# A change to a kernel

A Trainium2 kernel in raw Bass. Each change is traced through the code before it is run; then its result is given, and at the end why.

## The inputs

From the reference program:

~~~python
kernel_name = 'mk_perceiver_d1_seqx_r4_7f30c4'
~~~

The reference program's inputs, by name, type and shape:

~~~text
x: float32 [16, 64, 256]
ctx_1024: float32 [16, 1024, 256]
L0_xattn_cos: float32 [1024, 32]
L0_xattn_sin: float32 [1024, 32]
L0_xattn_ln_lat_g: float32 [256]
L0_xattn_ln_lat_b: float32 [256]
L0_xattn_ln_ctx_g: float32 [256]
L0_xattn_ln_ctx_b: float32 [256]
L0_xattn_Wq: float32 [256, 1024]
L0_xattn_Wkv: float32 [256, 2048]
L0_xattn_Wo: float32 [1024, 256]
L0_xattn_bo: float32 [256]
L0_attn_Wqkv: float32 [768, 256]
L0_attn_bqkv: float32 [768]
L0_attn_Wout: float32 [256, 256]
L0_attn_bout: float32 [256]
L0_attn_proj: float32 [16, 16, 64]
L0_ffn_Wg: float32 [256, 8]
L0_ffn_W1: float32 [8, 256, 1024]
L0_ffn_b1: float32 [8, 1024]
L0_ffn_W2: float32 [8, 1024, 256]
L0_ffn_b2: float32 [8, 256]
~~~

## The kernel

This version passes the check below. Parts that the changes do not touch are left out, as marked.

~~~python
from contextlib import ExitStack
import numpy as np
import concourse.bass as bass
from concourse import mybir
F32 = mybir.dt.float32
F32R = mybir.dt.float32r
U32 = mybir.dt.uint32
I32 = mybir.dt.int32
ALU = mybir.AluOpType
ACT = mybir.ActivationFunctionType
P = 128
B, N, D = 16, 64, 256
S = 1024
# ... lines 14 to 16 left out
KC = D // P
PAIRS = H // 2
ST = S // P
TOK = B * N
TT = TOK // P
# ... lines 22 to 26 left out
LOW, HIGH = float(np.exp(-CLIP)), float(np.exp(CLIP))
F = 1024
FT = F // P
E = 8
# ... lines 31 to 36 stand in the diff
APAIRS = AH // 2
WB, XB = 3, 3
def build(nc, x, ctx_1024, cos, sin, lat_g, lat_b, ctx_g, ctx_b, Wq, Wkv, Wo, bo, Wqkv, bqkv, Wout, bout, proj,
          Wg, W1, b1, W2, b2, out):
    with ExitStack() as ctx:
        def sem(name):
            return ctx.enter_context(nc.semaphore(name))
        def sb(name, shape, dt=F32, scope=ctx):
            return scope.enter_context(nc.sbuf_tensor(name, shape, dt))
        ident = sb("ident", [P, P])
        consts = sb("consts", [P, 8])
        vecs = sb("vecs", [P, 4, KC])
        bias = sb("bias", [P, 2, PAIRS])
# ... lines 50 to 64 left out
        ones = sb("ones", [P, P])
        iota = sb("iota", [P, GT])
        before = sb("before", [P, TT + 1, E])
        numbers = sb("numbers", [P, 1])
        wg = sb("wg", [P, KC, E])
# ... lines 70 to 106 left out
        lin = ctx.enter_context(ExitStack())
# ... lines 108 to 111 left out
        xfT = sb("xfT", [P, 2, D], F32, lin)
# ... lines 113 to 118 left out
        xn_all = sb("xn_all", [P, TOPK, TT, D + 2], F32, lin)
# ... lines 120 to 122 left out
        xsT = sb("xsT", [P, 2, KC, ROWS], F32, lin)
        wqkvT = sb("wqkvT", [P, KC, 3 * D], F32, lin)
        woutT = sb("woutT", [P, 2, D], F32, lin)
        feat_q = sb("feat_q", [P, 2, 4, 2, P], F32, lin)
        wo = sb("wo", [P, PAIRS, D], F32, lin)
        feat_k = sb("feat_k", [P, 2, 4, 2, P], F32, lin)
        am = sb("am", [P, 2, 2, APAIRS, N], F32, lin)
# ... lines 130 to 135 stand in the diff
        top_f = sb("top_f", [P, TT, 2], F32, lin)
# ... lines 137 to 143 stand in the diff
        of_slot = sb("of_slot", [P, TT, E], F32, lin)
        slot_of = sb("slot_of", [P, TT, TOPK, E], F32, lin)
        n_over = sb("n_over", [P, E, TOK // ROWS], F32, lin)
        n_upto = sb("n_upto", [P, E, E], F32, lin)
        group_in = sb("group_in", [P, GT, E], F32, lin)
        group_v = sb("group_v", [P, GT, E], F32, lin)
        group_r = sb("group_r", [P, GT], F32, lin)
        group_at = sb("group_at", [P, GT], I32, lin)
        group_cmp = sb("group_cmp", [P, GT, E], F32, lin)
        group_f = sb("group_f", [P, GT], F32, lin)
        group_expert = sb("group_expert", [P, GT], I32, lin)
        result_no = sb("result_no", [P, 2], U32, lin)
        w2_all = sb("w2_all", [P, E, FT, D], F32, lin)
        b2_all = sb("b2_all", [P, E, D], F32, lin)
        w1_two = sb("w1_two", [P, WB - 1, KC, F], F32, lin)
        w1 = [w1_two[:, 0], w1_two[:, 1], wo[:].rearrange("p (k a) d -> p k (a d)", k=KC)]
        xs = sb("xs", [P, XB, D + 2], F32, lin)
        gb2 = sb("gb2", [P, 2, D], F32, lin)
        ys = sb("ys", [P, 2, D], F32, lin)
        x_slots = nc.dram_tensor("x_slots", [E * TOK + ROWS, D + 2], F32, kind="Internal").ap()
        acc = nc.dram_tensor("acc", [TOK + ROWS, D], F32, kind="Internal").ap()
        bank = ctx.enter_context(nc.psum_tensor("bank", [P, 8, 512], F32))
        flat = bank[:].rearrange("p a b -> p (a b)")
        psK, psS = flat[:, 0:1024], flat[:, 1024:2048]
        psZ, psT, psZT, psO = bank[:, 4], bank[:, 5], bank[:, 6], bank[:, 7]
        heads = bank[:, 2:4].rearrange("p h (t n) -> p h t n", n=N)
        pr_by_head = pr[:].rearrange("p (t h n) -> p h t n", h=2, n=N)
        x_ld, wq_ld, wk_ld, wv_ld, wo_ld, cs_ld, vec_ld = (sem(n) for n in ("x_ld", "wq_ld", "wk_ld", "wv_ld", "wo_ld", "cs_ld", "vec_ld"))
        ctx_ld = [sem(f"ctx_ld{i}") for i in range(2)]
        vec2_ld, wout_ld, wqkv_ld, misc_ld, b2_ld, proj_ld = (sem(n) for n in ("vec2_ld", "wout_ld", "wqkv_ld", "misc_ld", "b2_ld", "proj_ld"))
        w1_ld = [sem(f"w1_ld{i}") for i in range(WB)]
        xs_ld = [sem(f"xs_ld{i}") for i in range(XB)]
# ... lines 176 to 182 stand in the diff
        lw_ps, lw_done, vec2_ps, vec2_done = sem("lw_ps"), sem("lw_done"), sem("vec2_ps"), sem("vec2_done")
        l_bn, l_stats, l_var, l_rstd, xn_done = ([sem(f"{n}{c}") for c in range(2)] for n in ("l_bn", "l_stats", "l_var", "l_rstd", "xn_done"))
        xnT_ps, xnT_done, v_ps, v_done, qk_ps, qk_done = (sem(n) for n in ("xnT_ps", "xnT_done", "v_ps", "v_done", "qk_ps", "qk_done"))
        f_ps, f_done, am_ps, am_done, c_ps, rec_done, att_done = (sem(n) for n in ("f_ps", "f_done", "am_ps", "am_done", "c_ps", "rec_done", "att_done"))
        b1_done = sem("b1_done")
        den_done, attT_ps, attT_done, w_ps, x1b_done, x2_done = (sem(n) for n in ("den_done", "attT_ps", "attT_done", "w_ps", "x1b_done", "x2_done"))
        xfT_ps, xfT_done, logit_ps, logit_done = (sem(n) for n in ("xfT_ps", "xfT_done", "logit_ps", "logit_done"))
        top_done, gap_done, gap_exp, gate_done = (sem(n) for n in ("top_done", "gap_done", "gap_exp", "gate_done"))
        pick_done, row_done, upto_done = sem("pick_done"), sem("row_done"), sem("upto_done")
        xs_ps, xsT_done, h_ps, relu_done, e_ps, gb2_done, ys_done = (
# ... lines 193 to 208 left out
        y_ps, y_done, out_st, bo_ld, x2_ld, xbo_done = (sem(n) for n in ("y_ps", "y_done", "out_st", "bo_ld", "x2_ld", "xbo_done"))
# ... lines 210 to 214 left out
        def expert_of(eng, g):
            return eng.value_load(group_expert[0:1, g:g + 1], min_val=0, max_val=E - 1)
        def place(j):
# ... lines 218 to 223 stand in the diff
            return bank[:, 6 + c if g == PAIRS - 1 else 2 - 2 * (g % 2) + c, :]
        block = ctx.enter_context(nc.Block())
        @block.sync
        def _(sp):
# ... lines 228 to 272 left out
            for j in range(STEPS):
# ... lines 274 to 281 left out
                if j == STEPS - 7:
# ... lines 283 to 286 left out
                    sp.dma_start(bout_all[:], bout.partition_broadcast(P)).then_inc(bo_ld, 16)
                    sp.dma_start(wqkv_raw, Wqkv.rearrange("(r p) c -> p r c", p=P)).then_inc(wqkv_ld, 16)
            sp.wait_ge(o_ps, STEPS)
            def second_weights(e):
                sp.dma_start(w2_all[:, e:e + 2], W2[e:e + 2].rearrange("e (f p) d -> p e f d", p=P)).then_inc(w2_ld, 16)
            def accumulate_from(t):
                sp.wait_ge(x2_done, t + 1)
                sp.dma_start(acc[t * P:(t + 1) * P, :], raw[:, 0, t]).then_inc(acc_st, 16)
                if t == 0:
# ... lines 296 to 306 stand in the diff
            def rows_in(g):
# ... lines 308 to 325 stand in the diff
                    first_weights(g + WB)
            sp.wait_ge(ys_st, 16 * GROUPS)
            sp.dma_start(out.rearrange("b n d -> (b n) d"), acc[0:TOK, :]).then_inc(out_st, 16)
            sp.wait_ge(out_st, 16)
        @block.gpsimd
        def _(pool):
            pool.memset(ident[:], 1.0).then_inc(ident_done, 1)
            pool.wait_ge(ident_done, 1)
            pool.affine_select(out=ident[:], in_=ident[:], compare_op=ALU.is_equal, fill=0.0, base=0,
# ... lines 335 to 396 left out
            def output_bias(t):
                if t == 0:
                    pool.wait_ge(bo_ld, 32)
                pool.wait_ge(xn_done[0], t + 1)
                pool.tensor_tensor(raw[:, 0, t], raw[:, 0, t], bout_all[:], ALU.add).then_inc(x1b_done, 1)
            def scatter(t):
# ... lines 403 to 429 stand in the diff
            act.copy(vecs[:].rearrange("p v k -> p (v k)"), psZ[:, 0:4 * KC]).then_inc(vec_done, 1)
            for f, tab in enumerate((ctab, stab)):
                act.wait_ge(tab_ps, f + 1)
                act.copy(tab[:], (psK, psS)[f]).then_inc(tab_done, 1)
            act.wait_ge(vec_done, 1)
            for t in range(TT):
                act.wait_ge(latT_ps, t + 1)
                for k in range(KC):
                    last = act.activation(latT[:, k, t * P:(t + 1) * P], (psZT if t % 2 else psO)[:, k * P:(k + 1) * P], ACT.Identity,
                                          bias=vecs[:, 1, k:k + 1], scale=vecs[:, 0, k:k + 1])
# ... lines 440 to 511 left out
            def keys_queries(t):
                act.wait_ge(qk_ps, t + 1)
                for r in range(4):
                    last = act.activation(qkT[:, t % 2, r], bank[:, 7, r * P:(r + 1) * P], ACT.Identity, bias=vecs2[:, E * FT + r:E * FT + r + 1])
                last.then_inc(qk_done, 1)
            def features(t):
                act.wait_ge(f_ps, t + 1)
                for x_, to in enumerate((feat_q, feat_k)):
# ... lines 520 to 563 stand in the diff
                dve.memset(consts[:, c:c + 1], v)
            dve.memset(x_hi[:, :, :, D:D + 2].bitcast(F32), 1.0)
            dve.memset(rz[:], 0.0).then_inc(consts_done, 1)
            dve.wait_ge(cs_ld, 32)
            for f in range(2):
                for r in range(4):
                    o = crep[:, f, :, r * HALF:(r + 1) * HALF]
                    last = dve.tensor_scalar(o, cs_raw[:, f], -1.0 if f == 1 and r % 2 == 1 else 1.0, None, ALU.mult)
# ... lines 572 to 661 left out
            def normalise(c, t):
                dve.wait_ge(l_rstd[c], t + 1)
                dve.wait_ge(l_stats[c], t + 1)
                if c == 0 and t >= 2:
                    dve.wait_ge(xnT_ps, t - 1)
                for to in (xn_all[:, 0, t, 0:D], xn_all[:, 1, t, 0:D]) if c else (xn[:, t % 2],):
                    dve.tensor_scalar(to, raw[:, 0, t], mom[:, c, t, 0:1], rsd[:, c, t:t + 1], ALU.subtract, ALU.mult).then_inc(xn_done[c], 1)
# ... lines 669 to 673 left out
            def values(t):
                if t == 0:
                    dve.wait_ge(misc_ld, 32)
                    dve.wait_ge(vbd_ones, 2)
                dve.wait_ge(v_ps, t + 1)
                for b in range(2):
                    rows, at = slice(b * N, (b + 1) * N), b * (AD + 1)
                    last = dve.tensor_tensor(vbd[rows, t % 2, :, at:at + AD], bank[rows, 6, 0:D].rearrange("p (h d) -> p h d", h=AH),
                                             v_bias[rows, :].rearrange("p (h d) -> p h d", h=AH), ALU.add)
                last.then_inc(v_done, 1)
            def masked(t):
                dve.wait_ge(am_ps, t + 1)
                for h in range(2):
                    dve.tensor_tensor(am[:, t % 2, h], bank[:, h].rearrange("p (g c) -> p g c", g=APAIRS),
                                      mask[:].unsqueeze(1).to_broadcast([P, APAIRS, N]), ALU.mult).then_inc(am_done, 1)
            def result(t):
                i = t % 2
                dve.wait_ge(c_ps, t + 1)
                cv = bank[:, 2, 0:APAIRS * 2 * (AD + 1)].rearrange("p (g b d) -> p g b d", g=APAIRS, b=2)
                dve.tensor_scalar(rec[:, i, 0], cv[:, :, :, AD], 1e-6, None, ALU.add).then_inc(den_done, 1)
                dve.wait_ge(den_done, t + 1)
                dve.reciprocal(rec[:, i, 1], rec[:, i, 0]).then_inc(rec_done, 1)
                dve.wait_ge(rec_done, t + 1)
                if t >= 2:
                    dve.wait_ge(attT_ps, t - 1)
                dve.tensor_tensor(att[:, i].rearrange("p b (g d) -> p g b d", g=APAIRS), cv[:, :, :, 0:AD],
                                  rec[:, i, 1].unsqueeze(3).to_broadcast([P, APAIRS, 2, AD]), ALU.mult).then_inc(att_done, 1)
            def residual(t):
                dve.wait_ge(w_ps, t + 1)
                dve.wait_ge(x1b_done, t + 1)
                dve.tensor_tensor(raw[:, 0, t], bank[:, 6, 0:D], raw[:, 0, t], ALU.add).then_inc(x2_done, 1)
                dve.wait_ge(x2_done, t + 1)
# ... lines 706 to 712 stand in the diff
                dve.tensor_tensor(gate[:, 0, t:t + 1], top[:, t, 1:2], top[:, t, 0:1], ALU.subtract).then_inc(gap_done, 1)
                dve.max_index(top_at[:, t], top[:, t], logit[:, t]).then_inc(top_done, 1)
                dve.wait_ge(top_done, 3 * t + 2)
                dve.tensor_copy(top_f[:, t], top_at[:, t, 0:2]).then_inc(top_done, 1)
                dve.wait_ge(top_done, 3 * t + 3)
                for k in range(TOPK):
                    dve.tensor_scalar(pick[:, k, t], iota[:, 0:E], top_f[:, t, k:k + 1], None, ALU.is_equal).then_inc(pick_done, 1)
# ... lines 720 to 722 left out
                if t >= 1:
                    dve.wait_ge(prefix_done, t)
                dve.tensor_tensor(before[:, t + 1], before[:, t], picked[:, t], ALU.add).then_inc(prefix_done, 1)
            def gates(t):
                dve.wait_ge(gap_exp, t + 1)
                dve.tensor_scalar(gate[:, 0, t:t + 1], gate[:, 1, t:t + 1], 1.0, None, ALU.add).then_inc(gate_done, 1)
                dve.wait_ge(gate_done, 2 * t + 1)
                dve.reciprocal(xn_all[:, 0, t, D + 1:D + 2], gate[:, 0, t:t + 1]).then_inc(gate_done, 1)
# ... lines 731 to 738 stand in the diff
                dve.tensor_tensor(slot_of[:, t], pick[:, :, t], of_slot[:, t].unsqueeze(1).to_broadcast([P, TOPK, E]), ALU.mult).then_inc(slot_step, 1)
                dve.wait_ge(slot_step, 3 * t + 2)
                dve.tensor_reduce(slot_f[:, :, t], slot_of[:, t], mybir.AxisListType.X, ALU.add).then_inc(slot_step, 1)
                dve.wait_ge(slot_step, 3 * t + 3)
                dve.tensor_copy(slot[:, :, t], slot_f[:, :, t]).then_inc(slot_done, 1)
            def constants():
# ... lines 745 to 748 left out
                dve.wait_ge(mask_done, 4)
                dve.wait_ge(lin_consts, 1)
                dve.tensor_tensor(upto[:], iota[:, 0:E].unsqueeze(2).to_broadcast([P, E, E]), iota[:, 0:E].unsqueeze(1).to_broadcast([P, E, E]),
# ... lines 752 to 757 stand in the diff
            for j in range(STEPS):
                step(j)
                if STEPS - 5 <= j <= STEPS - 2:
                    dve.wait_ge(bo_ld, 32)
                    dve.wait_ge(x2_ld, 16)
                    for t in range(2 * (j - STEPS + 5), 2 * (j - STEPS + 6)):
                        dve.tensor_tensor(raw[:, 0, t], raw[:, 0, t], bo_all[:], ALU.add).then_inc(xbo_done, 1)
            dve.wait_ge(xbo_done, TT)
            projected(0)
            normalise(0, 0)
# ... lines 768 to 831 stand in the diff
                dve.tensor_copy(result_no[:, g % 2:g % 2 + 1], xs[:, g % XB, D:D + 1]).then_inc(no_done, 1)
            def second_bias(g):
                if g == 0:
                    dve.wait_ge(b2_ld, 16)
                e = expert_of(dve, g)
                dve.tensor_scalar(gb2[:, g % 2], b2_all[:, bass.ds(e, 1)].rearrange("p o d -> p (o d)"), xs[:, g % XB, D + 1:D + 2], None, ALU.mult).then_inc(gb2_done, 1)
# ... lines 838 to 847 stand in the diff
                    rows_turned(g + 1)
                weighted_rows(g)
        @block.tensor
        def _(pe):
            pe.wait_ge(ident_done, 2)
            pe.wait_ge(vec_ld, 64)
            pe.transpose(psZ[:, 0:4 * KC], vec_rows[:], ident[0:4 * KC, 0:4 * KC]).then_inc(vec_ps, 1)
# ... lines 855 to 1008 left out
                if j == STEPS:
                    turn(0)
            def keys_queries(t):
# ... lines 1012 to 1019 stand in the diff
                last.then_inc(qk_ps, 1)
            def values(t):
                if t == 1:
# ... lines 1023 to 1030 stand in the diff
            def features(t):
                if t == 0:
                    pe.wait_ge(vec2_done, 1)
                    pe.wait_ge(y_done, 2)
# ... lines 1035 to 1037 left out
                pe.wait_ge(qk_done, t + 1)
# ... lines 1039 to 1043 left out
            def products(t):
                pe.wait_ge(f_done, 2 * (t + 1))
                for g in range(APAIRS):
                    for b in range(2):
                        for h in range(2):
                            rows, cols = slice(h * AM, (h + 1) * AM), slice(b * N, (b + 1) * N)
                            last = pe.matmul(bank[cols, h, g * N:(g + 1) * N], feat_k[rows, t % 2, g % 4, g // 4, cols], feat_q[rows, t % 2, g % 4, g // 4, cols],
                                             start=True, stop=True)
                last.then_inc(am_ps, 1)
            def weighted(t):
                w = 2 * (AD + 1)
                pe.wait_ge(v_done, t + 1)
                pe.wait_ge(am_done, 2 * (t + 1))
                for g in range(APAIRS):
                    for h in range(2):
                        last = pe.matmul(bank[h * N:(h + 1) * N, 2, g * w:(g + 1) * w], am[:, t % 2, h, g], vbd[:, t % 2, 2 * g + h], start=True, stop=True)
                last.then_inc(c_ps, 1)
            def turn_att(t):
                pe.wait_ge(att_done, t + 1)
                for b in range(2):
                    last = pe.transpose(bank[:, 5, b * P:(b + 1) * P], att[:, t % 2, b], ident[:])
                last.then_inc(attT_ps, 1)
            def project(t):
                pe.wait_ge(attT_done, t + 1)
# ... lines 1068 to 1074 stand in the diff
                last.then_inc(w_ps, 1)
# ... lines 1076 to 1164 stand in the diff
_OUTS = [((16, 64, 256), 'float32')]
def kernel(**inputs):
    import numpy as _np
# ... lines 1168 to 1183 left out
~~~

## The check

Each version is built for the chip and then run in the instruction-level simulator with its race detector on. The run must end, and the outputs must be finite and agree with the reference within bounds. A version can fail by a data race, a semaphore race, a deadlock, NaN or inf, wrong values, a read of memory that it has not written, or a refusal by the build. The simulator fills memory that was never written with NaN and refuses most reads of bytes that still belong to an earlier tile.

## Change 1, to the kernel above

~~~diff
--- before.py
+++ after.py
@@ -31,6 +31,9 @@
 TOPK = 2
 ROWS = P
 GROUPS = (TOPK * TOK + E * (ROWS - 1)) // ROWS
+EARLY_TILES = 5
+EARLY = -(-(TOPK * EARLY_TILES * P - E * (ROWS - 1)) // ROWS)
+LATE = GROUPS - EARLY
 GT = GROUPS + 1
 AH, AD, AM = 16, 16, 64
 CH = TOK // 2
@@ -130,6 +133,7 @@
         b1_now = sb("b1_now", [P, 2, FT], F32, lin)
         upto = sb("upto", [P, E, E], F32, lin)
         group_steps = sb("group_steps", [P, TOK // ROWS], F32, lin)
+        group_full = sb("group_full", [P, TOK // ROWS], F32, lin)
         logit = sb("logit", [P, TT, E], F32, lin)
         top = sb("top", [P, TT, 8], F32, lin)
         top_at = sb("top_at", [P, TT, 8], U32, lin)
@@ -137,7 +141,7 @@
         gate = sb("gate", [P, 4, TT], F32, lin)
         pick = sb("pick", [P, 2, TT, E], F32, lin)
         picked = sb("picked", [P, TT, E], F32, lin)
-        n_exp = sb("n_exp", [P, 3, E], F32, lin)
+        n_exp = sb("n_exp", [P, 6, E], F32, lin)
         slot_f = sb("slot_f", [P, TOPK, TT], F32, lin)
         slot = sb("slot", [P, TOPK, TT], I32, lin)
         slot_0 = sb("slot_0", [P, E], F32, lin)
@@ -176,7 +180,7 @@
         w2_ld, acc_st, ys_st = sem("w2_ld"), sem("acc_st"), sem("ys_st")
         fill_done, fill_st, scattered, prefix_done, rank_ps, count_done, slot_done, group_done, chosen = (
             sem(n) for n in ("fill_done", "fill_st", "scattered", "prefix_done", "rank_ps", "count_done", "slot_done", "group_done", "chosen"))
-        slot_step, total_ps = sem("slot_step"), sem("total_ps")
+        slot_step, early_ps, total_ps = sem("slot_step"), sem("early_ps"), sem("total_ps")
         no_done = sem("no_done")
         lin_consts, feat_w_zero, mask_done = sem("lin_consts"), sem("feat_w_zero"), sem("mask_done")
         vbd_zero, vbd_ones = sem("vbd_zero"), sem("vbd_ones")
@@ -218,6 +222,8 @@
             return (j // PAIRS) % 2, j % PAIRS
         def hT(g, f):
             return raw[:, 1, g % 2 * 4 + f // 2, f % 2 * ROWS:(f % 2 + 1) * ROWS]
+        def h_bank(g, f):
+            return bank[:, (0, 1, 3)[(g * FT // 2 + f // 2) % 3], f % 2 * ROWS:(f % 2 + 1) * ROWS]
         def y_bank(t):
             return bank[:, (2, 3)[t] if t < 2 else 4, 0:D]
         def q_bank(g, c):
@@ -296,11 +302,10 @@
                     sp.dma_start(acc[TOK:, :], raw[:, 0, t]).then_inc(acc_st, 16)
             for e in range(0, E, 2):
                 second_weights(e)
-            for t in range(TT):
+            for t in range(TT - 2):
                 accumulate_from(t)
-                if t == TT - 3:
-                    sp.wait_ge(y_ps, TT)
-                    sp.dma_start(b2_all[:], b2.partition_broadcast(P)).then_inc(b2_ld, 16)
+            sp.wait_ge(y_ps, TT)
+            sp.dma_start(b2_all[:], b2.partition_broadcast(P)).then_inc(b2_ld, 16)
             def first_weights(g):
                 e = expert_of(sp, g)
                 sp.dma_start(w1[g % WB], W1[bass.ds(e, 1)].rearrange("o (k p) f -> p (o k) f", p=P)).then_inc(w1_ld[g % WB], 16)
@@ -308,18 +313,23 @@
                 at = sp.value_load(group_at[0:1, g:g + 1], min_val=0, max_val=E * TOK)
                 sp.dma_start(xs[:, g % XB], x_slots[bass.ds(at, ROWS), :]).then_inc(xs_ld[g % XB], 16)
             sp.wait_ge(group_done, 1)
-            first_weights(0)
-            first_weights(1)
+            for g in range(EARLY):
+                first_weights(g)
             sp.wait_ge(group_done, 2)
+            sp.wait_ge(scattered, 16 * TOPK * EARLY_TILES)
+            for g in range(EARLY):
+                rows_in(g)
+            for t in range(TT - 2, TT):
+                accumulate_from(t)
+            sp.wait_ge(group_done, 3)
+            sp.wait_ge(h_ps, FT // 2)
+            first_weights(EARLY)
+            sp.wait_ge(group_done, 4)
             sp.wait_ge(scattered, 16 * TOPK * TT)
-            rows_in(0)
-            rows_in(1)
-            first_weights(2)
-            for g in range(GROUPS):
+            for g in range(1, GROUPS):
                 if g + 2 < GROUPS:
-                    if g >= 1:
-                        sp.wait_ge(ys_done, g)
-                        sp.wait_ge(no_done, g)
+                    sp.wait_ge(ys_done, g)
+                    sp.wait_ge(no_done, g)
                     rows_in(g + 2)
                 if g + WB < GROUPS:
                     sp.wait_ge(h_ps, FT // 2 * (g + 1))
@@ -403,27 +413,34 @@
                 if t == 0:
                     pool.wait_ge(fill_st, 16 * (STEPS + 1))
                 pool.wait_ge(slot_done, t + 1)
+                if t == EARLY_TILES:
+                    for g in range(EARLY):
+                        pool.wait_ge(xs_ld[g], 16)
                 for k in range(TOPK):
                     pool.indirect_dma_start(x_slots, bass.IndirectOffsetOnAxis(ap=slot[:, k, t:t + 1], axis=0), xn_all[:, k, t], None).then_inc(scattered, 16)
             moment_scale(0, 0)
             output_bias(0)
             moment_scale(0, 1)
-            for s in range(TT + 3):
-                if 0 <= s - 3:
-                    scatter(s - 3)
-                if 0 <= s - 1 < TT:
+            for s in range(TT + 1):
+                if 0 <= s - 1:
                     moment_scale(1, s - 1)
+                if 0 <= s - 2:
+                    scatter(s - 2)
                 if s + 2 < TT:
                     moment_scale(0, s + 2)
                 if s + 1 < TT:
                     output_bias(s + 1)
-            pool.wait_ge(acc_st, 16 * (TT + 1))
-            for g in range(GROUPS):
+            def add_rows(g):
                 pool.wait_ge(ys_done, g + 1)
                 if g >= 1:
                     pool.wait_ge(ys_st, 16 * g)
                 pool.indirect_dma_start(acc, bass.IndirectOffsetOnAxis(ap=result_no[:, g % 2:g % 2 + 1], axis=0), ys[:, g % 2], None,
                                         compute_op=ALU.add).then_inc(ys_st, 16)
+            pool.wait_ge(acc_st, 16 * (TT + 1))
+            add_rows(0)
+            scatter(TT - 1)
+            for g in range(1, GROUPS):
+                add_rows(g)
         @block.scalar
         def _(act):
             act.wait_ge(vec_ps, 1)
@@ -520,44 +537,58 @@
                     act.activation(to[:, t % 2], bank[:, 0:4, x_ * 2 * P:(x_ + 1) * 2 * P].rearrange("p r (b c) -> p r b c", b=2), ACT.Relu).then_inc(f_done, 1)
             def attention_turned(t):
                 act.wait_ge(attT_ps, t + 1)
+                if t:
+                    act.wait_ge(xfT_ps, t)
                 act.copy(attT[:, t % 2].rearrange("p b c -> p (b c)"), bank[:, 5, 0:D]).then_inc(attT_done, 1)
             def input_turned(t):
                 act.wait_ge(xfT_ps, t + 1)
-                act.copy(xfT[:, t % 2], bank[:, 5, 0:D]).then_inc(xfT_done, 1)
+                act.copy(xfT[:, t % 2], bank[:, 5, D:2 * D]).then_inc(xfT_done, 1)
             def gap_turned(t):
                 act.wait_ge(gap_done, t + 1)
                 act.activation(gate[:, 1, t:t + 1], gate[:, 0, t:t + 1], ACT.Exp).then_inc(gap_exp, 1)
-            for s in range(TT + 3):
-                if s < TT:
-                    keys_queries(s)
-                if 0 <= s - 3:
-                    gap_turned(s - 3)
-                if 0 <= s - 1 < TT:
+            for s in range(TT):
+                keys_queries(s)
+                if 0 <= s - 1:
                     attention_turned(s - 1)
-                if s < TT:
-                    features(s)
-                if 0 <= s - 2 < TT:
+                if 0 <= s - 2:
                     input_turned(s - 2)
+                    gap_turned(s - 2)
+                features(s)
                 if s + 1 < TT:
                     turned(s + 1)
             def bias_of(g):
                 e = expert_of(act, g)
                 act.copy(b1_now[:, g % 2], vecs2[:, bass.ds(e * FT, FT)]).then_inc(b1_done, 1)
+            def hidden(g, first, end):
+                if first == 0:
+                    act.wait_ge(b1_done, g + 1)
+                    if g >= 2:
+                        act.wait_ge(e_ps, g - 1)
+                for f in range(first, end):
+                    if f % 2 == 0:
+                        act.wait_ge(h_ps, FT // 2 * g + f // 2 + 1)
+                    act.activation(hT(g, f), h_bank(g, f), ACT.Relu, bias=b1_now[:, g % 2, f:f + 1]).then_inc(relu_done, 1)
+            attention_turned(TT - 1)
+            input_turned(TT - 2)
             act.wait_ge(group_done, 1)
             bias_of(0)
-            for g in range(GROUPS):
+            gap_turned(TT - 2)
+            hidden(0, 0, FT // 2)
+            hidden(0, FT // 2, FT)
+            bias_of(1)
+            input_turned(TT - 1)
+            hidden(1, 0, FT // 2)
+            gap_turned(TT - 1)
+            hidden(1, FT // 2, FT)
+            act.wait_ge(relu_done, FT)
+            bias_of(2)
+            for g in range(2, GROUPS):
                 if g + 1 < GROUPS:
-                    if g >= 1:
-                        act.wait_ge(relu_done, FT * g)
+                    if g == EARLY - 1:
+                        act.wait_ge(group_done, 3)
+                    act.wait_ge(relu_done, FT * g)
                     bias_of(g + 1)
-                act.wait_ge(b1_done, g + 1)
-                if g >= 2:
-                    act.wait_ge(e_ps, g - 1)
-                for f in range(FT):
-                    if f % 2 == 0:
-                        act.wait_ge(h_ps, FT // 2 * g + f // 2 + 1)
-                    act.activation(hT(g, f), bank[:, f // 2, f % 2 * ROWS:(f % 2 + 1) * ROWS], ACT.Relu,
-                                   bias=b1_now[:, g % 2, f:f + 1]).then_inc(relu_done, 1)
+                hidden(g, 0, FT)
         @block.vector
         def _(dve):
             for c, v in ((2, -0.5), (3, EPS)):
@@ -706,7 +737,7 @@
                 moments(1, t)
             def gating(t):
                 dve.wait_ge(logit_ps, t + 1)
-                dve.tensor_copy(logit[:, t], bank[:, 6, 0:E]).then_inc(logit_done, 1)
+                dve.tensor_copy(logit[:, t], bank[:, 7, 0:E]).then_inc(logit_done, 1)
                 dve.wait_ge(logit_done, t + 1)
                 dve.max(top[:, t], logit[:, t]).then_inc(top_done, 1)
                 dve.wait_ge(top_done, 3 * t + 1)
@@ -731,8 +762,7 @@
                 dve.wait_ge(gate_done, 2 * t + 2)
                 dve.tensor_tensor(xn_all[:, 1, t, D + 1:D + 2], gate[:, 1, t:t + 1], xn_all[:, 0, t, D + 1:D + 2], ALU.mult).then_inc(row_done, 1)
             def slots(t):
-                if t < TT - 1:
-                    gates(t)
+                gates(t)
                 dve.wait_ge(rank_ps, t + 1)
                 dve.tensor_tensor(of_slot[:, t], bank[:, 7, 0:E], slot_0[:], ALU.add).then_inc(slot_step, 1)
                 dve.wait_ge(slot_step, 3 * t + 1)
@@ -752,6 +782,7 @@
                                   ALU.is_ge).then_inc(upto_done, 1)
                 dve.tensor_scalar(slot_0[:], iota[:, 0:E], float(TOK), -1.0, ALU.mult, ALU.add)
                 dve.tensor_scalar(group_steps[:], iota[:, 0:TOK // ROWS], float(ROWS), None, ALU.mult)
+                dve.tensor_scalar(group_full[:], iota[:, 0:TOK // ROWS], float(ROWS), float(ROWS), ALU.mult, ALU.add)
                 for k in range(TOPK):
                     dve.scalar_tensor_tensor(out=xn_all[:, k, :, D], in0=iota[:, 0:TT], scalar=float(P), in1=numbers[:].to_broadcast([P, TT]),
                                              op0=ALU.mult, op1=ALU.add)
@@ -768,64 +799,77 @@
             step(STEPS)
             projected(1)
             constants()
-            for s in range(TT + 3):
-                if 0 <= s - 1 < TT:
+            def group_experts(rows_of, thresholds, op, first, n, done, early=None):
+                k = TOK // ROWS
+                ranks = iota[:, 0:n].unsqueeze(2).to_broadcast([P, n, E])
+                dve.tensor_tensor(n_over[:], rows_of.unsqueeze(2).to_broadcast([P, E, k]), thresholds[:].unsqueeze(1).to_broadcast([P, E, k]),
+                                  op).then_inc(count_done, 1)
+                dve.wait_ge(count_done, done + 1)
+                dve.tensor_reduce(n_exp[:, 0], n_over[:], mybir.AxisListType.X, ALU.add).then_inc(count_done, 1)
+                dve.wait_ge(count_done, done + 2)
+                if early is not None:
+                    dve.tensor_tensor(n_exp[:, 0], n_exp[:, 0], early, ALU.add).then_inc(count_done, 1)
+                    done += 1
+                    dve.wait_ge(count_done, done + 2)
+                dve.tensor_tensor(n_upto[:], n_exp[:, 0].unsqueeze(1).to_broadcast([P, E, E]), upto[:], ALU.mult).then_inc(count_done, 1)
+                dve.wait_ge(count_done, done + 3)
+                dve.tensor_reduce(n_exp[:, 1], n_upto[:], mybir.AxisListType.X, ALU.add).then_inc(count_done, 1)
+                dve.wait_ge(count_done, done + 4)
+                dve.tensor_tensor(group_cmp[:, 0:n], ranks, n_exp[:, 1].unsqueeze(1).to_broadcast([P, n, E]), ALU.is_ge).then_inc(count_done, 1)
+                dve.tensor_tensor(n_exp[:, 2], n_exp[:, 1], n_exp[:, 0], ALU.subtract).then_inc(count_done, 1)
+                dve.wait_ge(count_done, done + 5)
+                dve.tensor_reduce(group_f[:, 0:n], group_cmp[:, 0:n], mybir.AxisListType.X, ALU.add).then_inc(count_done, 1)
+                dve.wait_ge(count_done, done + 7)
+                dve.tensor_scalar(group_expert[:, first:first + n], group_f[:, 0:n], float(E - 1), None, ALU.min).then_inc(group_done, 1)
+            def group_rows(first, n, done, early=None):
+                ranks = iota[:, 0:n].unsqueeze(2).to_broadcast([P, n, E])
+                dve.tensor_tensor(group_in[:, 0:n], ranks, n_exp[:, 2].unsqueeze(1).to_broadcast([P, n, E]), ALU.is_ge).then_inc(count_done, 1)
+                dve.wait_ge(count_done, done + 1)
+                dve.tensor_tensor(group_in[:, 0:n], group_in[:, 0:n], group_cmp[:, 0:n], ALU.subtract).then_inc(count_done, 1)
+                if early is not None:
+                    dve.tensor_tensor(n_exp[:, 2], n_exp[:, 2], early, ALU.add).then_inc(count_done, 1)
+                    done += 1
+                    dve.wait_ge(count_done, done + 2)
+                dve.scalar_tensor_tensor(out=n_exp[:, 3], in0=n_exp[:, 2], scalar=-float(ROWS), in1=slot_0[:], op0=ALU.mult, op1=ALU.add).then_inc(count_done, 1)
+                dve.tensor_scalar(group_r[:, 0:n], iota[:, 0:n], float(ROWS), 1.0 - E * TOK, ALU.mult, ALU.add).then_inc(count_done, 1)
+                dve.wait_ge(count_done, done + 4)
+                dve.tensor_tensor(group_v[:, 0:n], group_r[:, 0:n].unsqueeze(2).to_broadcast([P, n, E]),
+                                  n_exp[:, 3].unsqueeze(1).to_broadcast([P, n, E]), ALU.add).then_inc(count_done, 1)
+                dve.wait_ge(count_done, done + 5)
+                dve.tensor_tensor(group_v[:, 0:n], group_v[:, 0:n], group_in[:, 0:n], ALU.mult).then_inc(count_done, 1)
+                dve.wait_ge(count_done, done + 6)
+                dve.tensor_reduce(group_r[:, 0:n], group_v[:, 0:n], mybir.AxisListType.X, ALU.add).then_inc(count_done, 1)
+                dve.wait_ge(count_done, done + 7)
+                dve.tensor_scalar(group_at[:, first:first + n], group_r[:, 0:n], float(E * TOK), None, ALU.add).then_inc(group_done, 1)
+            def early_groups():
+                dve.wait_ge(early_ps, 1)
+                group_experts(bank[:, 4, 0:E], group_full, ALU.is_ge, 0, EARLY, 0)
+                group_rows(0, EARLY, 7)
+                dve.tensor_scalar(n_exp[:, 4], n_exp[:, 1], float(EARLY), None, ALU.min).then_inc(count_done, 1)
+                dve.wait_ge(count_done, 15)
+                dve.scalar_tensor_tensor(out=n_exp[:, 5], in0=n_exp[:, 2], scalar=float(EARLY), in1=n_exp[:, 4], op0=ALU.min, op1=ALU.subtract).then_inc(count_done, 1)
+            for s in range(TT):
+                if 0 <= s - 1:
                     result(s - 1)
-                if 0 <= s - 3:
-                    gating(s - 3)
-                if s < TT:
-                    values(s)
-                if 0 <= s - 3 < TT - 1:
-                    slots(s - 3)
-                if 0 <= s - 1 < TT:
+                values(s)
+                if 0 <= s - 2:
+                    gating(s - 2)
+                if 0 <= s - 1:
                     residual(s - 1)
+                if 0 <= s - 2:
+                    slots(s - 2)
                 if s + 1 < TT:
                     normalise(0, s + 1)
-                if s < TT:
-                    masked(s)
-                if 0 <= s - 1 < TT:
+                masked(s)
+                if s == EARLY_TILES + 1:
+                    early_groups()
+                if 0 <= s - 1:
                     normalise(1, s - 1)
                 if s + 2 < TT:
                     projected(s + 2)
-            dve.wait_ge(top_done, 3 * TT)
-            dve.wait_ge(total_ps, 1)
-            rows_of = bank[:, 3, 0:E]
-            n = TOK // ROWS
-            dve.tensor_tensor(n_over[:], rows_of.unsqueeze(2).to_broadcast([P, E, n]), group_steps[:].unsqueeze(1).to_broadcast([P, E, n]),
-                              ALU.is_gt).then_inc(count_done, 1)
-            dve.wait_ge(count_done, 1)
-            dve.tensor_reduce(n_exp[:, 0], n_over[:], mybir.AxisListType.X, ALU.add).then_inc(count_done, 1)
-            dve.wait_ge(count_done, 2)
-            dve.tensor_tensor(n_upto[:], n_exp[:, 0].unsqueeze(1).to_broadcast([P, E, E]), upto[:], ALU.mult).then_inc(count_done, 1)
-            dve.wait_ge(count_done, 3)
-            dve.tensor_reduce(n_exp[:, 1], n_upto[:], mybir.AxisListType.X, ALU.add).then_inc(count_done, 1)
-            dve.wait_ge(count_done, 4)
-            ranks = iota[:].unsqueeze(2).to_broadcast([P, GT, E])
-            dve.tensor_tensor(group_cmp[:], ranks, n_exp[:, 1].unsqueeze(1).to_broadcast([P, GT, E]), ALU.is_ge).then_inc(count_done, 1)
-            dve.tensor_tensor(n_exp[:, 2], n_exp[:, 1], n_exp[:, 0], ALU.subtract).then_inc(count_done, 1)
-            dve.wait_ge(count_done, 5)
-            dve.tensor_reduce(group_f[:], group_cmp[:], mybir.AxisListType.X, ALU.add).then_inc(count_done, 1)
-            dve.wait_ge(count_done, 7)
-            dve.tensor_scalar(group_expert[:], group_f[:], float(E - 1), None, ALU.min).then_inc(group_done, 1)
-            gates(TT - 1)
-            slots(TT - 1)
-            dve.tensor_tensor(group_in[:], ranks, n_exp[:, 2].unsqueeze(1).to_broadcast([P, GT, E]), ALU.is_ge).then_inc(count_done, 1)
-            dve.wait_ge(count_done, 8)
-            dve.tensor_tensor(group_in[:], group_in[:], group_cmp[:], ALU.subtract).then_inc(count_done, 1)
-            dve.scalar_tensor_tensor(out=n_exp[:, 2], in0=n_exp[:, 2], scalar=-float(ROWS), in1=slot_0[:], op0=ALU.mult, op1=ALU.add).then_inc(count_done, 1)
-            dve.tensor_scalar(group_r[:], iota[:], float(ROWS), 1.0 - E * TOK, ALU.mult, ALU.add).then_inc(count_done, 1)
-            dve.wait_ge(count_done, 11)
-            dve.tensor_tensor(group_v[:], group_r[:].unsqueeze(2).to_broadcast([P, GT, E]), n_exp[:, 2].unsqueeze(1).to_broadcast([P, GT, E]),
-                              ALU.add).then_inc(count_done, 1)
-            dve.wait_ge(count_done, 12)
-            dve.tensor_tensor(group_v[:], group_v[:], group_in[:], ALU.mult).then_inc(count_done, 1)
-            dve.wait_ge(count_done, 13)
-            dve.tensor_reduce(group_r[:], group_v[:], mybir.AxisListType.X, ALU.add).then_inc(count_done, 1)
-            dve.wait_ge(count_done, 14)
-            dve.tensor_scalar(group_at[:], group_r[:], float(E * TOK), None, ALU.add).then_inc(group_done, 1)
             def rows_turned(g):
                 dve.wait_ge(xs_ps, g + 1)
-                dve.tensor_copy(xsT[:, g % 2], bank[:, 6 + g % 2, 0:D].rearrange("p (k c) -> p k c", k=KC)).then_inc(xsT_done, 1)
+                dve.tensor_copy(xsT[:, g % 2], bank[:, 2, 0:D].rearrange("p (k c) -> p k c", k=KC)).then_inc(xsT_done, 1)
             def numbers_of(g):
                 if g >= 2:
                     dve.wait_ge(ys_st, 16 * (g - 1))
@@ -838,10 +882,32 @@
             def weighted_rows(g):
                 dve.wait_ge(gb2_done, g + 1)
                 dve.wait_ge(e_ps, g + 1)
-                dve.scalar_tensor_tensor(out=ys[:, g % 2], in0=bank[:, 4 + g % 2, 0:D], scalar=xs[:, g % XB, D + 1:D + 2], in1=gb2[:, g % 2],
+                dve.scalar_tensor_tensor(out=ys[:, g % 2], in0=bank[:, 4, 0:D], scalar=xs[:, g % XB, D + 1:D + 2], in1=gb2[:, g % 2],
                                          op0=ALU.mult, op1=ALU.add).then_inc(ys_done, 1)
+            result(TT - 1)
             rows_turned(0)
-            for g in range(GROUPS):
+            gating(TT - 2)
+            residual(TT - 1)
+            slots(TT - 2)
+            normalise(1, TT - 1)
+            second_bias(0)
+            numbers_of(0)
+            rows_turned(1)
+            weighted_rows(0)
+            gating(TT - 1)
+            second_bias(1)
+            numbers_of(1)
+            rows_turned(2)
+            slots(TT - 1)
+            dve.wait_ge(total_ps, 1)
+            group_experts(bank[:, 7, E:2 * E], group_steps, ALU.is_gt, EARLY, LATE, 16, n_exp[:, 5])
+            group_rows(EARLY, LATE, 24, n_exp[:, 5])
+            weighted_rows(1)
+            second_bias(2)
+            numbers_of(2)
+            weighted_rows(2)
+            rows_turned(3)
+            for g in range(3, GROUPS):
                 second_bias(g)
                 numbers_of(g)
                 if g + 1 < GROUPS:
@@ -1012,8 +1078,8 @@
                 pe.wait_ge(xnT_done, t + 1)
                 if t == 0:
                     pe.wait_ge(o_done, STEPS)
-                if t >= 4:
-                    pe.wait_ge(slot_step, 3 * (t - 4) + 1)
+                if t >= 3:
+                    pe.wait_ge(slot_step, 3 * (t - 3) + 1)
                 for r in range(4):
                     for k in range(KC):
                         last = pe.matmul(bank[:, 7, r * P:(r + 1) * P], wqkvT[:, k, r * P:(r + 1) * P], xnT[:, t % 2, k], start=(k == 0), stop=(k == KC - 1))
@@ -1023,8 +1089,6 @@
                     pe.wait_ge(v_done, 1)
                 if t >= 2:
                     pe.wait_ge(x2_done, t - 1)
-                if t >= 3:
-                    pe.wait_ge(logit_done, t - 2)
                 for k in range(KC):
                     last = pe.matmul(bank[:, 6, 0:D], xnT[:, t % 2, k], wqkvT[:, k, 2 * D:3 * D], start=(k == 0), stop=(k == KC - 1))
                 last.then_inc(v_ps, 1)
@@ -1068,7 +1132,7 @@
                 if t < TT - 1:
                     pe.wait_ge(v_done, t + 2)
                 else:
-                    pe.wait_ge(logit_done, t - 1)
+                    pe.wait_ge(x2_done, t)
                 for h in range(2):
                     for b in range(2):
                         last = pe.matmul(bank[b * N:(b + 1) * N, 6, 0:D], attT[:, t % 2, b, h * N:(h + 1) * N], woutT[:, h], start=(h == 0), stop=(h == 1))
@@ -1076,89 +1140,110 @@
             def turn_input(t):
                 pe.wait_ge(xn_done[1], 2 * t + 1)
                 for k in range(KC):
-                    last = pe.transpose(bank[:, 5, k * P:(k + 1) * P], xn_all[:, 0, t, k * P:(k + 1) * P], ident[:])
+                    last = pe.transpose(bank[:, 5, D + k * P:D + (k + 1) * P], xn_all[:, 0, t, k * P:(k + 1) * P], ident[:])
                 last.then_inc(xfT_ps, 1)
             def logits(t):
                 pe.wait_ge(xfT_done, t + 1)
-                if t < TT - 1:
-                    pe.wait_ge(x2_done, t + 2)
-                else:
-                    pe.wait_ge(logit_done, t)
+                if t + 2 < TT:
+                    pe.wait_ge(qk_done, t + 3)
+                if t:
+                    pe.wait_ge(slot_step, 3 * (t - 1) + 1)
                 for k in range(KC):
-                    last = pe.matmul(bank[:, 6, 0:E], xfT[:, t % 2, k * P:(k + 1) * P], wg[:, k], start=(k == 0), stop=(k == KC - 1))
+                    last = pe.matmul(bank[:, 7, 0:E], xfT[:, t % 2, k * P:(k + 1) * P], wg[:, k], start=(k == 0), stop=(k == KC - 1))
                 last.then_inc(logit_ps, 1)
             def rank(t):
                 pe.wait_ge(chosen, t + 1)
-                if t + 3 < TT:
-                    pe.wait_ge(qk_done, t + 4)
                 if t:
                     pe.wait_ge(prefix_done, t)
-                    pe.wait_ge(slot_step, 3 * (t - 1) + 1)
                 pe.matmul(bank[:, 7, 0:E], square[:], picked[:, t], start=True, stop=False, skip_group_check=True)
                 pe.matmul(bank[:, 7, 0:E], ones[:], before[:, t], start=False, stop=True, skip_group_check=True).then_inc(rank_ps, 1)
-            for s in range(TT + 2):
-                if s < TT:
-                    keys_queries(s)
-                    values(s)
-                if 0 <= s - 1 < TT:
+            for s in range(TT):
+                keys_queries(s)
+                values(s)
+                if 0 <= s - 1:
                     turn_att(s - 1)
+                if 0 <= s - 2:
+                    turn_input(s - 2)
                 if s + 2 < TT:
                     project_heads(s + 2, 0, 4)
-                if 0 <= s - 3:
-                    rank(s - 3)
-                if s < TT:
-                    features(s)
-                if 0 <= s - 1 < TT:
+                if 0 <= s - 2:
+                    logits(s - 2)
+                features(s)
+                if 0 <= s - 1:
                     project(s - 1)
+                if 0 <= s - 2:
+                    rank(s - 2)
+                if s == EARLY_TILES + 1:
+                    pe.wait_ge(y_done, TT)
+                    pe.wait_ge(prefix_done, EARLY_TILES)
+                    pe.matmul(bank[:, 4, 0:E], ones[:], before[:, EARLY_TILES], start=True, stop=True).then_inc(early_ps, 1)
                 if s + 2 < TT:
                     project_heads(s + 2, 4, 6)
-                if 0 <= s - 2 < TT:
-                    turn_input(s - 2)
-                if s < TT:
-                    products(s)
+                products(s)
                 if s + 2 < TT:
                     project_heads(s + 2, 6, PAIRS)
-                if 0 <= s - 2 < TT:
-                    logits(s - 2)
                 if s + 1 < TT:
                     turn(s + 1)
-                if s < TT:
-                    weighted(s)
-            pe.wait_ge(prefix_done, TT)
-            pe.matmul(bank[:, 3, 0:E], ones[:], before[:, TT], start=True, stop=True).then_inc(total_ps, 1)
-            rank(TT - 1)
+                weighted(s)
             def rows_turned(g):
                 pe.wait_ge(xs_ld[g % XB], 16 * (g // XB + 1))
-                if g >= 2:
-                    pe.wait_ge(xsT_done, g - 1)
+                if g:
+                    pe.wait_ge(xsT_done, g)
                 for k in range(KC):
-                    last = pe.transpose(bank[:, 6 + g % 2, k * P:(k + 1) * P], xs[:, g % XB, k * P:(k + 1) * P], ident[:])
+                    last = pe.transpose(bank[:, 2, k * P:(k + 1) * P], xs[:, g % XB, k * P:(k + 1) * P], ident[:])
                 last.then_inc(xs_ps, 1)
-            pe.wait_ge(group_done, 1)
-            pe.wait_ge(slot_done, TT)
-            rows_turned(0)
-            pe.wait_ge(w2_ld, 16 * E // 2)
-            for g in range(GROUPS):
-                e = expert_of(pe, g)
-                pe.wait_ge(w1_ld[g % WB], 16 * (g // WB + 1))
-                pe.wait_ge(xsT_done, g + 1)
-                for f in range(FT):
-                    if g and f % 2 == 0:
-                        pe.wait_ge(relu_done, FT * (g - 1) + f + 2)
+            def hidden(g, first, end):
+                if first == 0:
+                    pe.wait_ge(w1_ld[g % WB], 16 * (g // WB + 1))
+                    pe.wait_ge(xsT_done, g + 1)
+                for f in range(first, end):
+                    if f % 2 == 0 and g * FT + f >= 6:
+                        pe.wait_ge(relu_done, g * FT + f - 4)
                     for k in range(KC):
-                        last = pe.matmul(bank[:, f // 2, f % 2 * ROWS:(f % 2 + 1) * ROWS], w1[g % WB][:, k, f * P:(f + 1) * P], xsT[:, g % 2, k],
-                                         start=(k == 0), stop=(k == KC - 1))
+                        last = pe.matmul(h_bank(g, f), w1[g % WB][:, k, f * P:(f + 1) * P], xsT[:, g % 2, k], start=(k == 0), stop=(k == KC - 1))
                     if f % 2 == 1:
                         last.then_inc(h_ps, 1)
+            def rows_out(g):
+                e = expert_of(pe, g)
+                if g == 0:
+                    pe.wait_ge(w2_ld, 16 * E // 2)
+                    pe.wait_ge(count_done, 1)
+                else:
+                    pe.wait_ge(ys_done, g)
+                for f in range(FT):
+                    pe.wait_ge(relu_done, FT * g + f + 1)
+                    last = pe.matmul(bank[:, 4, 0:D], hT(g, f), w2_all[:, bass.ds(e, 1), f].rearrange("p o d -> p (o d)"),
+                                     start=(f == 0), stop=(f == FT - 1))
+                last.then_inc(e_ps, 1)
+            turn_att(TT - 1)
+            turn_input(TT - 2)
+            pe.wait_ge(group_done, 2)
+            rows_turned(0)
+            logits(TT - 2)
+            hidden(0, 0, FT // 2)
+            project(TT - 1)
+            rank(TT - 2)
+            hidden(0, FT // 2, FT)
+            rows_turned(1)
+            rows_out(0)
+            turn_input(TT - 1)
+            hidden(1, 0, FT // 2)
+            logits(TT - 1)
+            hidden(1, FT // 2, FT)
+            rows_turned(2)
+            pe.wait_ge(prefix_done, TT)
+            pe.matmul(bank[:, 7, E:2 * E], ones[:], before[:, TT], start=True, stop=True).then_inc(total_ps, 1)
+            rank(TT - 1)
+            rows_out(1)
+            hidden(2, 0, FT)
+            rows_out(2)
+            pe.wait_ge(group_done, 4)
+            rows_turned(3)
+            for g in range(EARLY, GROUPS):
+                hidden(g, 0, FT)
                 if g + 1 < GROUPS:
                     rows_turned(g + 1)
-                if g >= 2:
-                    pe.wait_ge(ys_done, g - 1)
-                for f in range(FT):
-                    pe.wait_ge(relu_done, FT * g + f + 1)
-                    last = pe.matmul(bank[:, 4 + g % 2, 0:D], hT(g, f), w2_all[:, bass.ds(e, 1), f].rearrange("p o d -> p (o d)"),
-                                     start=(f == 0), stop=(f == FT - 1))
-                last.then_inc(e_ps, 1)
+                rows_out(g)
 _INS = ['x', 'ctx_1024', 'L0_xattn_cos', 'L0_xattn_sin', 'L0_xattn_ln_lat_g', 'L0_xattn_ln_lat_b', 'L0_xattn_ln_ctx_g',
         'L0_xattn_ln_ctx_b', 'L0_xattn_Wq', 'L0_xattn_Wkv', 'L0_xattn_Wo', 'L0_xattn_bo', 'L0_attn_Wqkv', 'L0_attn_bqkv',
         'L0_attn_Wout', 'L0_attn_bout', 'L0_attn_proj', 'L0_ffn_Wg', 'L0_ffn_W1', 'L0_ffn_b1', 'L0_ffn_W2', 'L0_ffn_b2']
~~~

### Trace

1. Hunks in order.
   - New constants EARLY_TILES, EARLY, LATE; `group_full`; `n_exp` grows to 6; semaphore `early_ps`; `h_bank` over banks 0, 1, 3.
   - SP: `accumulate_from(6)` and `(7)` move behind the early row loads; weights 0 to 2 load early; new waits on `group_done` 3 and 4.
   - Pool: `scatter` comes one stage earlier, with an `xs_ld` wait at tile 5; `scatter(7)` follows `add_rows(0)`.
   - ACT: `xfT` moves to bank 5 upper half; the tail interleaves with `hidden`.
   - DVE: logits read from bank 7; group tables built in two parts; `xsT` from bank 2, `ys` from bank 4.
   - PE: waits of `keys_queries`, `values`, `project`, `logits` and `rank` change; early count in bank 4, total in bank 7 columns E:2E; tail rewritten.

2. Constants. GROUPS = 3064 // 128 = 23. EARLY = -(-264 // 128) = 3, LATE = 20, GT = 24. Five tiles give 1280 rows; the sum of floor(count/128) is at least 264/128, so 3 full groups always exist. `group_full` is 128(k+1) with `is_ge`, which counts the floor. Growth is 32 + 96 bytes per partition.

3. Do the `count_done` numbers match the waits? Early experts: 1, 2, 3, 4, then compare 5, subtract 6, reduce 7. Rows with done=7: 8, 9, 10, 11 (waits 11), 12, 13, 14. Then `n_exp[:, 4]` is 15 and `n_exp[:, 5]` is 16. Late with done=16: 17, 18, add 19 with done becoming 17, waits 20, 21, 22, 24. Rows with done=24: 25, 26, add 27 with done 25, then 28, 29, waits 29, 30, 31, 32. Every wait equals its producer's count.

4. Are the late values right? `n_exp[:, 5]` = min(exclusive,3) - min(inclusive,3), minus the groups already taken. Early `group_rows` writes `n_exp[:, 3]`, so `n_exp[:, 2]` is still the exclusive prefix. Late: n0 = ceil - taken; `group_in` uses the unadjusted prefix; then n2 - taken gives at = e*1024 + 128(rank - prefix + taken). Padding ranks give E*TOK. At most 23 - 3 = 20 groups remain. The arithmetic holds.

5. Can early row loads meet later scatters? SP waits `scattered` 160, that is tiles 0 to 4. Could scatter(5) supply part of it? Pool waits `xs_ld[0..2]` at 16 before issuing scatter(5), and those follow the 160 wait. Both the DRAM access and the semaphore are ordered. Rows below the floor come from tiles 0 to 4, so they are filled.

6. Bank 5. PE `turn_input(s-2)` writes columns 256:512 right after `turn_att(s-1)` wrote 0:256. Might ACT read the lower half meanwhile, a PE-write against ACT-read collision on one bank by the Trainium skill's PSUM page? `attention_turned(t)` now has `act.wait_ge(xfT_ps, t)`, which is `turn_input(t-1)` finished. The next PE writes sit behind `project` (`attT_done`) and `logits` (`xfT_done`). In the tail, `turn_input(7)` follows `logits(6)` and `project(7)`. Closed.

7. Bank 7. `keys_queries(3)` waits `slot_step` 1, tile 0's rank read. `logits(t)` waits `qk_done` t+3 and `slot_step` 3(t-1)+1; for t=6, `features(7)` already waited `qk_done` 8. `rank(t)` waits `chosen` t+1, after gating's copy. The total waits `prefix_done` 8, again after gating(7); DVE reads it after `rank_ps` 8 and `total_ps`. `rank(7)` with start clears bits, not data, so the total stays. Bank 6: `values(t)` waits `x2_done` t-1, and `project(7)` waits `x2_done` 7, which is residual(6)'s read.

8. Bank 4. The early matmul waits `y_done` 8. `rows_out(0)` waits `count_done` 1, the only DVE read of it; later ones wait `ys_done` g. Bank 2: `rows_turned(0)` follows `turn_att(7)`'s `att_done` 8, so result(7) has read; later ones wait `xsT_done` g. Banks 0, 1, 3: `weighted(7)` waited `am_done` 16 and `products(7)` waited `f_done` 16. Pair p reuses p-3, whose last relu count is 2p-4 = g*FT+f-4, exactly the wait. For g=1, f=2: pair 5, wait 6, pair 2. Correct.

9. Buffers. `hT` slot g%2 is guarded by `e_ps` g-1. `b1_now` slot 0 for group 2 waits `relu_done` 8; group 3 waits 16 and `group_done` 3. `xsT` slot 0 is rewritten after `xs_ps` 3, behind hidden(0) in PE order, which the TensorE page gives as completion order. `xs` slot 0 is refilled by rows_in(3) after `ys_done` 1 and `no_done` 1. `w1[0]` is refilled after `h_ps` 4, `w1[1]` after 8. `wo` as third slot is loaded after `y_ps` 8. `result_no` and `ys` slot 0 wait `ys_st` 16. DVE's first `expert_of` follows `xs_ps` 1, which follows PE's `group_done` 2.

10. Does the loop block? At s=6 DVE runs gating(4), residual(5), slots(4), masked(6), early_groups; PE posts `early_ps` after rank(4), before products(6). Pool's scatter(5) at s=7 needs SP's loads, which need `x2_done` 6, `group_done` 2 and scatter(4), all from stage 6. moment_scale(1,6), needed by normalise(1,6), precedes scatter(5). No cycle.

11. Tail. PE: rows_turned(0), logits(6), half of hidden(0), project(7), rank(6). DVE takes rows_turned(0), gating(6), residual(7), slots(6) in that order. ACT does gap_turned(6) before hidden(0), and gap_done 7 needs only logits(6). Pool: moment_scale(1,7), then scatter(6), so normalise(1,7) proceeds. PE then rows_out(0) (relu 8), turn_input(7) (`xn_done` 15), hidden(1), logits(7), total, rank(7). DVE's weighted_rows(0) needs only `e_ps` 1. rows_out(2) needs `ys_done` 2, after the late tables, whose inputs PE already sent. Pool's add_rows(0) needs `acc_st` 144 and `ys_done` 1; SP reaches accumulate_from(7) once residual(7) is done. scatter(7) then gives 256 and rows_in(3), and PE's rows_turned(3) follows. No cycle either.

12. Last trips. SP g=20 loads rows for 22; weights stop at g=19 with 22. PE runs groups 3 to 22, DVE 3 to 22, ACT 2 to 22. Pool adds 23. Counts agree.

13. Left-out lines: the bank of `turn`, the other users of `raw[:, 1]`, and what `w1_two` may share after an earlier scope ends. `turn(s+1)` follows both bank 5 closures and `keys_queries` waits `xnT_done`, so bank 5 there would be safe.

14. Forecast: no printed line fails. The riskiest new access is PE's write of bank 5's upper half beside ACT's lower-half read, closed by `act.wait_ge(xfT_ps, t)`. Remaining doubt lies in the omitted aliases of memory now written earlier.

Verdict before the run: it passes the check (chance of passing: 83 in 100).

### Result

The version passed the check. It also gave the right result on a Trainium2 chip.

## Why change 1 passed

A near version failed with a data race:

~~~text
PsumBankConflict: PSUM bank conflict (core 0): DVE READ(bank) and the earlier PE WRITE(bank) both use PSUM bank 7, partitions 0-31, and nothing orders them: the earlier instruction is PE instruction #10658 and engine DVE is only synchronized with PE instructions through #10657.
Prior Instruction I-22433 :  PE Matmult wait:S[prefix_done]>=8 out=[dt.float32@bank_set+3592:[[4096, 128], [1, 8]]] in=[dt.float32@before_set+64:[[72, 128], [1, 8]], dt.float32@ones_set:[[128, 128], [1, 128]]] start_tensor_calc=True stop_tensor_calc=True tile_size=(128, 128) tile_position=(0, 0)  update:S[total_ps]++1
[cut]
~~~

From that version to this one:

~~~diff
--- before.py
+++ after.py
@@ -1232,7 +1232,7 @@
             hidden(1, FT // 2, FT)
             rows_turned(2)
-            rank(TT - 1)
             pe.wait_ge(prefix_done, TT)
             pe.matmul(bank[:, 7, E:2 * E], ones[:], before[:, TT], start=True, stop=True).then_inc(total_ps, 1)
+            rank(TT - 1)
             rows_out(1)
             hidden(2, 0, FT)
~~~

The tightest spot is bank 7 at the end of routing. `slots(TT - 1)` waits `rank_ps` 8 and reads `bank[:, 7, 0:E]`, while the total now goes to `bank[:, 7, E:2 * E]` of the same bank. The Trainium skill's PSUM page says a TensorE write and a VectorE read in one bank and quadrant collide even at disjoint columns, and that matmuls complete in program order.

Here the total matmul stands before `rank(TT - 1)`, so `rank_ps` 8 also covers it, and no printed PE write to bank 7 follows. The total itself waits `prefix_done` 8, which DVE gives only after the copy in `gating(TT - 1)`. The start flag of `rank(TT - 1)` clears bits, not data, so the total survives until `group_experts` reads it.

In the near version `rank(TT - 1)` came first. The message's write is at 3592 = 7*512 + 8 with `update:S[total_ps]++1`: the total, #10658. DVE was synchronized only through #10657, by position the rank matmul. The read is not named; likely it is the one in `slots(TT - 1)`, since the later read waits `total_ps`. Nothing ordered that read against the total. The chip run of this version was right; the near version on a chip is not run.

The trace in hindsight. The forecast was right. Step 7 decided bank 7, but only in part: it ordered the total after `gating(7)` and showed that `rank(7)` keeps its data. It never asked what write could overlap the read in `slots(7)`, the pair that the order of the two matmuls protects. Step 14 put the main risk in bank 5 instead.

Step 11 is false in "weighted_rows(0) needs only `e_ps` 1": the code also has `dve.wait_ge(gb2_done, g + 1)`, so `gb2_done` 1 is needed, given by `second_bias(0)` just earlier. The conclusion stands.

Step 13 rested on left-out lines, and step 10 used the unprinted body of `moment_scale`. The pass settles for the simulator the doubts about aliases and the bank of `turn`.

To carry over. When a matmul result is moved into a PSUM bank that another result shares, check that the waits VectorE has passed before each read, the one releasing it or an earlier one, together cover every earlier-issued PE write to that bank and quadrant, and that no later PE write can start during the read, even at other columns.
